# A change to a kernel

A Trainium2 kernel in raw Bass. Each change is traced through the code before it is run; then its result is given, and at the end why.

## The inputs

From the reference program:

~~~python
kernel_name = 'mk_prb_d1_jaxref_r4_40b166'
_drawn_inputs = setup_inputs
def setup_inputs(seed: int=0):
    np.random.seed(seed)
    _w = jnp.asarray
    def _L0_attn_setup():
        import jax, jax.numpy as jnp
        import numpy as np
        import math
        FACTOR = 1
        key = jax.random.key(seed)
        x = jax.random.normal(key, (8, 128, 1024), dtype=jnp.float32)
        return {'x': x}
    _L0_attn_in = _L0_attn_setup()
    def _L0_ffn_setup():
        import jax, jax.numpy as jnp
        import numpy as np
        _TRIPLES = [(1, 2, 3), (1, 4, 5), (1, 7, 6), (2, 4, 6), (2, 5, 7), (3, 4, 7), (3, 6, 5)]
        def _oct_struct():
            S = np.zeros((8, 8, 8), np.float32)
            S[0, 0, 0] = 1.0
            for i in range(1, 8):
                S[0, i, i] = 1.0
                S[i, 0, i] = 1.0
                S[i, i, 0] = -1.0
            for a, b, c in _TRIPLES:
                for x, y, z in ((a, b, c), (b, c, a), (c, a, b)):
                    S[x, y, z] = 1.0
                    S[y, x, z] = -1.0
            return jnp.asarray(S)
        S_OCT = _oct_struct()
        N_EMBD = 1024
        HIDDEN = 2732
        def ternary_dequant(W):
            scale = jnp.mean(jnp.abs(W))
            Wq = scale * jnp.clip(jnp.round(W / scale), -1.0, 1.0)
            return W + jax.lax.stop_gradient(Wq - W)
        def oct_ternary_linear(xp, W):
            Wq = ternary_dequant(W)
            M = jnp.einsum('jik,jod->koid', S_OCT, Wq)
            return jnp.einsum('...id,koid->...ko', xp, M)
        key = jax.random.key(seed)
        k1, k2, k3, k4 = jax.random.split(key, 4)
        B, T = (2, 512)
        d8, h8 = (N_EMBD // 8, HIDDEN // 8)
        std_in = 1.0 / np.sqrt(N_EMBD)
        std_h = 1.0 / np.sqrt(HIDDEN)
        return {'x': jax.random.normal(k1, (B, T, N_EMBD), jnp.float32), 'w_gate': jax.random.normal(k2, (8, h8, d8), jnp.float32) * std_in, 'w_up': jax.random.normal(k3, (8, h8, d8), jnp.float32) * std_in, 'w_down': jax.random.normal(k4, (8, d8, h8), jnp.float32) * std_h}
    _L0_ffn_in = _L0_ffn_setup()
    _d = {'L0_attn_x': _L0_attn_in['x'], 'L0_ffn_w_gate': _L0_ffn_in['w_gate'], 'L0_ffn_w_up': _L0_ffn_in['w_up'], 'L0_ffn_w_down': _L0_ffn_in['w_down']}
    _x0 = _d['L0_attn_x']
    _d['L0_attn_x'] = jax.random.normal(jax.random.fold_in(jax.random.key(seed), 1), (1, 2048, 1024), dtype=_x0.dtype)
    del _x0
    return _d
def setup_inputs(seed=0):
    import zlib
    import numpy as np
    out = dict(_drawn_inputs(seed))
    spreads = {}
    factors = {}
    for name, (base, spread) in spreads.items():
        noise = np.random.default_rng([zlib.crc32(name.encode()), seed]).standard_normal(out[name].shape)
        drawn = base * np.exp(spread * noise) if base else spread * noise
        out[name] = jnp.asarray(drawn.astype(out[name].dtype))
    for name, factor in factors.items():
        out[name] = (out[name] * factor).astype(out[name].dtype)
    return out
~~~

## The kernel

This version passes the check below. Parts that the changes do not touch are left out, as marked.

~~~python
def octonion_ffn_attention_kernel(nc, x, w_gate, w_up, w_down, dft, lag, out):
    import concourse.bass as bass
    from concourse import mybir
    from contextlib import ExitStack
    F32, F16, I32 = mybir.dt.float32, mybir.dt.float16, mybir.dt.int32
    ALU, ACT, AX = mybir.AluOpType, mybir.ActivationFunctionType, mybir.AxisListType
    P = 128
    ROWS, D = x.shape
    NJ, HB, DB = w_gate.shape
    NC = 3
    CH = -(-HB // NC)
    WIDE = tuple(len(range(c, HB, NC)) for c in range(NC))
    T = 256
    NT = T // P
    G = ROWS // T
    NTILE = ROWS // P
    N_W = NJ * HB * DB
    EPS = 1e-5
    XS = 512.0
    HS = 2.0 ** -7
    POWER = 1.0 / 4096.0
    MARGIN = 112.0
    LAG_SCALE = 16.0
    NL = lag.shape[2]
    NQ = dft.shape[1]
    TOP = 6
    STEPS = 35
    UP_SPECTRAL = (((0, 0, 10), (0, 11, 12), (1, 1, 13), (1, 10, 11), (2, 4, 8), (2, 15, 14), (3, 5, 15), (3, 14, 9)),
                   ((0, 6, 12), (0, 7, 8), (1, 12, 13), (1, 13, 9), (2, 2, 14), (2, 3, 10), (3, 8, 15), (3, 9, 11)))
    UP_TERMS = (((0, 18, 1), (0, 19, 5), (1, 20, 3), (1, 23, 6), (2, 16, 2), (2, 21, 4), (3, 17, 7), (3, 22, 0)),
                ((0, 19, 1), (0, 20, 6), (1, 18, 4), (1, 23, 2), (2, 21, 0), (2, 22, 5), (3, 16, 7), (3, 17, 3)))
    DOWN_SPECTRAL = (((0, 2, 9), (0, 9, 13), (1, 3, 12), (1, 8, 8), (2, 6, 11), (2, 13, 15), (3, 7, 14), (3, 12, 10)),
                     ((0, 0, 15), (0, 11, 8), (1, 1, 9), (1, 10, 14), (2, 4, 13), (2, 15, 10), (3, 5, 11), (3, 14, 12)))
    DOWN_TERMS = (((0, 20, 2), (0, 23, 7), (1, 16, 1), (1, 17, 5), (2, 18, 3), (2, 21, 4), (3, 19, 6), (3, 22, 0)),
                  ((0, 21, 2), (0, 24, 4), (1, 19, 0), (1, 20, 7), (2, 22, 5), (2, 23, 1), (3, 18, 6), (3, 25, 3)))
    UP_EIGHTS = ((16, 0, 1, 1), (17, 1, 3, -1), (20, 4, 2, 1), (22, 6, 2, -1))
    DOWN_EIGHTS = ((16, 0, 4, 1), (20, 4, 2, -1), (22, 6, 2, 1), (24, 0, 2, -1))
    NS, NSD = 24, 26
    DIRECTS = 2
# ... lines 40 to 45 left out
    DIRECT = [[(k // 2, j, 4 * (i % 2) + i // 2, -sign if k == 6 else sign) for (j, i), (k, sign) in product.items() if k % 2 == Y] for Y in range(2)]
# ... lines 47 to 51 left out
    OPEN = len(opening)
    units = [u for u, _ in opening]
# ... lines 54 to 66 left out
    N = len(units)
# ... lines 68 to 74 left out
    def is_direct(u):
        return u[0] in "GU" and u[1] == 0 and u[2] < DIRECTS
    def rank(kinds, direct=(False, True)):
        return {u: i for i, u in enumerate(u for u in units if u[0] in kinds and is_direct(u) in direct)}
# ... lines 79 to 84 left out
    g_no, u_no, n_no = rank("G"), rank("U"), rank("N")
    LAST = len(u_no) - 1
# ... lines 87 to 121 left out
        _, g, c, Y = u
# ... lines 123 to 132 left out
    with ctx:
        def sb(name, shape, dt):
            return ctx.enter_context(nc.sbuf_tensor(name, shape, dt))
        def sem(name):
            return ctx.enter_context(nc.semaphore(name))
# ... lines 138 to 142 left out
        hx = sb("hx", [P, 4, 4, T], F32)
# ... lines 144 to 146 left out
        xr = sb("xr", [P, NT, D], F32)
# ... lines 148 to 156 left out
        few = sb("few", [P, 24], F32)
# ... lines 158 to 162 left out
        sm = sb("sm", [P, NTILE], F32)
# ... lines 164 to 197 left out
        acc = ctx.enter_context(nc.psum_tensor("acc", [P, 4, 2, 512], F32))
        def bank_pair(n, rows=P):
            return acc[0:rows, bank[n], :, :]
        x_in = [sem(f"x_in{t}") for t in range(NT)]; zx_in = [sem(f"zx_in{t}") for t in range(NT)]
# ... lines 202 to 221 left out
        def operand(g, c, t, form, level):
            rows = slice(0, WIDE[c])
            if (g, c) == (G - 1, NC - 1):
                return xop[rows, G % 2, form, level, P * t:P * (t + 1)]
            return hop[rows, halves[g, c][t], form, level, :]
        def last_operands(t, first, level):
            return xop[0:CH, G % 2, first:first + 4, level, P * t:P * (t + 1)]
        def half_of(g, c, first, level):
            if (g, c) == (G - 1, NC - 1):
                return by_tile(xop[0:CH, G % 2, first:first + 4, level, :])
            a, b = halves[g, c]
            return hop[0:CH, a:b + 1:b - a, first:first + 4, level, :]
        def by_tile(a):
            return a.rearrange("p i (b t) -> p b i t", t=P)
        last_h = bank_pair(place["U", G - 1, NC - 1, 1], CH).rearrange("p b (i t) -> p (b i) t", t=T)
        last_sums = bank_pair(place["N", G - 1, 1], CH).rearrange("p b (i t) -> p (b i) t", t=T)
        @block.sync
        def _(sp):
            for t in range(NT):
                sp.dma_start(xr[:, t, :], x_rows[t, :, :]).then_inc(x_in[t], 16)
            sp.wait_ge(row_zero, 1)
            for lo, hi in ((96, 112), (112, 113)):
# ... lines 244 to 259 left out
            def load_x(g):
                sp.wait_ge(x_mm, x_no["X", g - 1, 1] + 1)
                sp.wait_ge(dot_done, NT * g)
                for t in range(NT):
                    sp.dma_start(xr[:, t, :], x_rows[NT * g + t, :, :]).then_inc(x_in[t], 16)
            load_x(1)
            load_x(2)
# ... lines 267 to 288 left out
        def _(pe):
            pe.wait_ge(const_done, 2)
            def bank_free(u):
# ... lines 292 to 294 left out
                elif kind == "U":
                    pe.wait_ge(h_done, u_no[u] + 1)
                elif kind == "N":
                    pe.wait_ge(out_done, n_no[u] + 1)
# ... lines 299 to 308 left out
            def take_banks(u):
                if owner[u]:
                    bank_free(owner[u])
            def sums_ready(u):
                t = ("T", "GU".index(u[0]), u[2])
                if t == ("T", 0, 0):
                    pe.wait_ge(first_slots, 1)
                else:
                    pe.wait_ge(slots_done, slots_no[t] + 1)
            def eights_ready(u):
                pe.wait_ge(eights_done, eights_no["T", "GU".index(u[0]), u[2]] + 1)
# ... lines 320 to 361 left out
            def idle_work(k):
                for _ in range(k):
                    nc.tensor.transpose(acc[:, 3, 1, 0:P], ident[:, :], ident[:, :])
            def x_unit(u):
                take_banks(u)
                pe.wait_ge(norm_done, NT * u[1] + NT)
                for i in range(4):
                    for t in range(NT):
                        j = 2 * i + u[2]
                        last = nc.tensor.transpose(acc[:, bank[place[u]], i // 2, T * (i % 2) + P * t:T * (i % 2) + P * (t + 1)],
                                                   xr[:, t, DB * j:DB * (j + 1)], ident[:, :])
                last.then_inc(x_mm, 1)
            def spectrum(u):
                take_banks(u)
                if u[1] == 0:
                    pe.wait_ge(tab_in, 32)
                pe.wait_ge(fold_done, u[1] + 1)
                pe.wait_ge(xhs_done, x_no["X", u[1], 0] + 1)
                for m in range(NQ):
                    for q in range(NQ):
                        fold = xop[:, u[1] % 2, 9, 0, :] if q == 0 else fold1[:, :]
                        last = nc.tensor.matmul(acc[:, bank[place[u]], 0, T * m:T * (m + 1)], dft_sb[:, q, P * m:P * (m + 1)], fold,
                                                start=m == 0 and q == 0, stop=m == NQ - 1 and q == NQ - 1)
                last.then_inc(dft_mm, 1)
            def lags(u):
                pe.wait_ge(power_done, f_no[u] + 1)
                for t in range(NT):
                    for m in range(NQ):
                        last = nc.tensor.matmul(acc[:, bank[place[u]], 1, NL * t:NL * (t + 1)], pw[:, m, P * t:P * (t + 1)], lag_sb[:, m, :],
                                                start=t == 0 and m == 0, stop=t == NT - 1 and m == NQ - 1)
                last.then_inc(lag_mm, 1)
# ... lines 393 to 409 left out
            def total(m, u):
                pe.wait_ge(abs_done[m], 3 if m == 0 else 1)
                nc.tensor.matmul(acc[:, bank[place[u]], 0, P - 4:P], ones[:, :], asum[:, m, :], start=True, stop=True).then_inc(total_mm, 1)
            def down(n, u, which, chunks=range(NC), banks=(0, 1)):
                _, g, t = u
                table = DOWN_SPECTRAL if which == 0 else DOWN_TERMS
                seen = set()
                for c in chunks:
                    if which == 0:
                        pe.wait_ge(h_ready, min(u_no["U", g, c, 1] + 1, LAST))
                        if u_no["U", g, c, 1] == LAST:
                            pe.wait_ge(tail_ready, t + 1)
                    for Y in range(2):
                        for i, (s, slot, form) in enumerate(table[Y]):
                            for level in range(2) if s // 2 in banks else ():
                                at = T * (s % 2) + P * Y
                                last = nc.tensor.matmul(acc[:, bank[n], s // 2, at:at + P], operand(g, c, t, form, level),
                                                        wd[0:WIDE[c], slot, c, :], start=which == 0 and c == 0 and s // 2 not in seen,
                                                        stop=c == NC - 1 and Y == 1 and i % 4 == 3 and level == 1, skip_group_check=which == 1)
                                seen.add(s // 2)
                if u == ("N", G - 1, 1) and banks == (1,):
                    last.then_inc(half_mm, 1)
                elif NC - 1 in chunks and (1 in banks or which == 1 and u == ("N", G - 1, 1)):
                    last.then_inc(spec_mm if which == 0 else term_mm, 1)
            idle_work(62)
# ... lines 435 to 467 left out
            direct(("G", 0, 1, 1), 0)
            weights(("T", 2, 1))
            direct(("G", 0, 1, 1), 1)
            direct(("U", 0, 1, 0), 0)
            weights(("T", 2, 2))
            direct(("U", 0, 1, 0), 1)
            direct(("U", 0, 1, 1), 0)
            direct(("U", 0, 1, 1), 1)
            def second_half(v, banks=(0, 1)):
                if v[0] in "GU":
                    if v[3] == 0 and v[1:3] in ((0, 2), (1, 0), (1, 1)):
                        eights_ready(v)
                    pe.wait_ge(y_done, 4 * quad_no[v] + 4)
                    gate_up(place[v], v, 1)
                elif v[0] == "N":
                    pe.wait_ge(y_done, 4 * quad_no[v] + 4)
                    down(place[v], v, 1, banks=banks)
            for n in range(OPEN, N + 2):
                at = inner.get(units[n]) if n < N else None
                if at == "f":
                    second_half(units[n - 2])
                if n < N:
                    u = units[n]
                    kind = u[0]
                    if kind in "GUNR":
                        take_banks(u)
                    if kind in "GU":
                        if u[3] == 0 and u[1:3] in ((0, 2), (1, 0), (1, 1)):
                            sums_ready(u)
                        if kind == "G" and u[1] and u[2:] == (0, 0):
                            pe.wait_ge(x_ready, 2 * u[1] + 2)
                        gate_up(n, u, 0)
                    elif kind == "N":
                        if u == ("N", 0, 0):
                            pe.wait_ge(slots_done, len(slots_no))
                            pe.wait_ge(eights_done, eights_no["T", 2, 2] + 1)
                        if u[1] < G - 1:
                            down(n, u, 0)
                        elif u[2] == 0:
                            down(n, u, 0, (0, 1))
                            pe.wait_ge(tail_ready, NT)
                            down(n + 1, units[n + 1], 0, (0,))
                            down(n, u, 0, (2,))
                        else:
                            down(n, u, 0, (1, 2))
                    elif kind == "X":
                        x_unit(u)
                    elif kind == "F":
                        spectrum(u)
                    elif kind == "R":
                        pe.wait_ge(flag_sum, 1)
                        nc.tensor.matmul(acc[:, bank[n], 0, 0:1], ones[:, :], fs[:, :], start=True, stop=True).then_inc(flag_mm, 1)
                if at == "next":
                    lags(units[n - 1])
                if at == "x":
                    second_half(units[n - 2], (0,))
                elif at == "gate":
                    second_half(units[n - 3], (1,))
                    second_half(units[n - 2])
                elif n >= 2 and units[n - 2] == ("N", G - 1, 1):
                    second_half(units[n - 2], (1,))
                    second_half(units[n - 2], (0,))
                elif at != "f" and n >= OPEN + 2:
                    second_half(units[n - 2])
                if n in lags_at:
                    lags(lags_at[n])
        @block.scalar
        def _(act):
            act.wait_ge(const_done, 2)
            nc.scalar.activation(junk[:, 0:1], ones[:, 0:1], ACT.Silu).then_inc(table_in, 1)
            act.wait_ge(table_in, 1)
            def dump(g):
                return pk[:, :, :, :].rearrange("p a i t -> p (a i t)") if g == 2 else junk[:, :]
            def row_sum(g, t):
                k = NT * g + t
                act.wait_ge(x_in[t], 16 * (g + 1))
                act.wait_ge(sum_done, k - 1)
                act.wait_ge(var_done, NT * g)
                if g == 2:
                    act.wait_ge(l1_done, 16)
                nc.scalar.activation(dump(g), xr[:, t, :], ACT.Copy, accum_out=sm[:, k:k + 1]).then_inc(sum_done, 1)
                if t == NT - 1:
                    act.wait_ge(sum_done, k)
                    nc.scalar.activation(nm[:, NT * g:NT * g + NT], sm[:, NT * g:NT * g + NT], ACT.Copy, scale=-1.0 / D).then_inc(mean_done, 1)
            def row_var(g, t):
                k = NT * g + t
                if g:
                    act.wait_ge(mean_done, g)
                    act.wait_ge(sum_done, NT * g + 1)
                else:
                    act.wait_ge((first_mean, second_mean)[t], 1)
                if k:
                    act.wait_ge(var_done, k)
                nc.scalar.activation(dump(g), xr[:, t, :], ACT.Square, bias=nm[:, k:k + 1], accum_out=vr[:, k:k + 1]).then_inc(var_done, 1)
            def normalise(g, t):
                k = NT * g + t
                act.wait_ge(ln_done, g + 1)
                nc.scalar.activation(xr[:, t, :], xr[:, t, :], ACT.Identity, bias=nmrs[:, k:k + 1], scale=rs[:, k:k + 1]).then_inc(norm_done, 1)
            def absolute(m):
                act.wait_ge(w_in[m], 64 if m < 2 else 16)
                act.wait_ge(zeroed, 1)
                whole = NJ * NC * DB
                if m == 0:
                    act.wait_ge(gate_rest, 16)
                    most = whole // 4 * 3
                    nc.scalar.activation(abs_junk[0:CH, most:whole], stage[0][0:CH, most:whole], ACT.Abs, accum_out=asum[0:CH, 0, 2:3]).then_inc(abs_done[0], 1)
                elif m == 1:
                    act.wait_ge(abs_done[0], 3)
                    nc.scalar.activation(abs_junk[0:CH, 0:whole], stage[1][0:CH, :], ACT.Abs, accum_out=asum[0:CH, 1, 0:1]).then_inc(abs_done[1], 1)
                else:
                    act.wait_ge(abs_done[1], 1)
# ... lines 579 to 596 left out
            def negate(u):
                _, m, c = u
                act.wait_ge(tern_done, 2 * t_no[u] + 2)
                if u == ("T", 1, 1):
                    act.wait_ge(var_done, 2 * NT)
                nc.scalar.activation(negated[m, c][:, :, 0:WIDE[c]], (wg, wu)[m][:, c, 2 * NJ:3 * NJ, 0:WIDE[c]], ACT.Copy, scale=-1.0).then_inc(neg_done, 1)
            def eights(u):
# ... lines 604 to 606 left out
                if u == ("T", 0, 0):
                    act.wait_ge(first_pairs, 1)
                elif m < 2:
                    act.wait_ge(pairs_done, slots_no[u] + 1)
                if m < 2 and c < DIRECTS:
# ... lines 612 to 636 left out
            def x_high(u):
                act.wait_ge(x_mm, x_no[u] + 1)
                nc.scalar.activation(xop[:, u[1] % 2, 4 * u[2]:4 * u[2] + 4, 0, :], bank_pair(place[u]).rearrange("p b (i t) -> p (b i) t", t=T),
                                     ACT.Copy, scale=XS).then_inc(xhi_done, 1)
            def x_sums_high(u):
                act.wait_ge(y_done, 4 * quad_no[u] + 4)
                nc.scalar.activation(xop[:, u[1] % 2, NJ + 4 * u[2]:NJ + 4 * u[2] + 4, 0, :],
                                     bank_pair(place[u]).rearrange("p b (i t) -> p (b i) t", t=T), ACT.Copy).then_inc(xhs_done, 1)
            def power(u):
                act.wait_ge(dft_mm, f_no[u] + 1)
                nc.scalar.activation(pw[:, :, :].rearrange("p m t -> p (m t)"), acc[:, bank[place[u]], 0, :], ACT.Square, scale=POWER).then_inc(power_done, 1)
            def silu(u):
# ... lines 649 to 652 left out
                if m >= 4:
                    act.wait_ge(h_free, m - 3)
                if m == 0:
                    act.wait_ge(scales_done, 1)
                if u[3] == 0:
                    nc.scalar.activation(hx[0:CH, m % 4, 0:3, :], four[:, 0:3, :], ACT.Silu, scale=pos[0:CH, :])
                    nc.scalar.activation(hx[0:CH, m % 4, 3, :], four[:, 3, :], ACT.Silu, scale=neg[0:CH, :]).then_inc(silu_done, 1)
                else:
                    nc.scalar.activation(hx[0:CH, m % 4, :, :], four, ACT.Silu, scale=pos[0:CH, :]).then_inc(silu_done, 1)
            def h_high(u):
                _, g, c, Y = u
# ... lines 664 to 672 left out
                for v in free_after[g, c]:
                    act.wait_ge(term_mm, prod_no[v] + 1)
                nc.scalar.activation(half_of(g, c, 4 * Y, 0), by_tile(h), ACT.Copy).then_inc(hhi_done, 1)
            def h_sums_high(u):
                _, g, c, Y = u
                m = u_no[u]
                if m < LAST:
                    act.wait_ge(hs_done, 2 * m + 2)
                    sums = hs[:, 0:4, :]
                else:
                    act.wait_ge(tail_sum, 2)
                    sums = last_sums
                nc.scalar.activation(half_of(g, c, NJ + 4 * Y, 0), by_tile(sums), ACT.Copy).then_inc(hhs_done if m < LAST else tail_high, 1)
            act.wait_ge(x_in[0], 16)
            nc.scalar.activation(junk[:, :], xr[:, 0, :], ACT.Copy, accum_out=sm[:, 0:1]).then_inc(sum_done, 1)
            act.wait_ge(sum_done, 1)
            nc.scalar.activation(nm[:, 0:1], sm[:, 0:1], ACT.Copy, scale=-1.0 / D).then_inc(first_mean, 1)
# ... lines 690 to 747 left out
            eights(("T", 0, 1))
            for n in range(OPEN, N + 8):
                if n in norm_at:
                    normalise(norm_at[n], 0)
# ... lines 752 to 766 left out
                if 2 <= n < N and units[n - 2] == ("U", G - 1, NC - 1, 1):
                    for b in range(2):
                        act.wait_ge(tail_mult, b + 1)
                        nc.scalar.activation(hx[0:CH, LAST % 4, 2 * b + 1, :], last_h[:, 2 * b + 1, :], ACT.Copy).then_inc(tail_odd, 1)
                if n < N:
                    u = units[n]
# ... lines 773 to 775 left out
                        x_high(u)
                    if u[0] == "F":
                        power(u)
                if n in x_sums:
                    x_sums_high(x_sums[n])
                if n in silu_at:
                    silu(silu_at[n])
                if n == OPEN + 1:
                    eights(("T", 1, 1))
                if n in sum_at:
                    row_sum(sum_at[n], 0)
                    row_sum(sum_at[n], 1)
                if n in var_at:
                    row_var(*var_at[n])
            act.wait_ge(flag_done, 1)
            rows_left = act.value_load(flag[0:1, 0:1])
            with act.If(rows_left > 0):
                act.wait_ge(out_st, 16 * NTILE + 16)
                with act.Fori(0, NTILE) as n:
                    act.dma_start(slow_x[:, :], x[bass.ds(P * n, P), :]).then_inc(s_sem["x_in"], 16)
                    act.dma_start(slow_out[:, :], out[bass.ds(P * n, P), :]).then_inc(s_sem["x_in"], 16)
                    act.wait_ge(s_sem["ex_in"], n + 1)
                    nc.scalar.activation(slow_w[:, :], slow_corr[:, :], ACT.Exp, bias=slow_neg[:, :]).then_inc(s_sem["act"], 1)
                    act.wait_ge(s_sem["ob"], n + 1)
                    act.dma_start(out[bass.ds(P * n, P), :], slow_out[:, :]).then_inc(s_sem["st"], 16)
                    act.wait_ge(s_sem["st"], 16 * n + 16)
                    act.nop()
            act.nop()
        @block.vector
        def _(dve):
            count = [0]
            def link(ins):
                count[0] += 1
                ins.then_inc(chain, 1)
                dve.wait_ge(chain, count[0])
            nc.vector.memset(asum[:, :, :], 0.0).then_inc(zeroed, 1)
            for wm in (wg, wu):
                nc.vector.memset(wm[:, :, :, WIDE[2]:P], 0.0).then_inc(padded, 1)
            dve.wait_ge(padded, 2)
            dve.wait_ge(zeroed, 1)
            def thresholds(m, u):
                dve.wait_ge(total_mm, m + 1)
                nc.vector.tensor_reduce(tot[:, m:m + 1], acc[:, bank[place[u]], 0, P - 4:P], AX.X, ALU.add).then_inc(total_read, 1)
                dve.wait_ge(total_read, m + 1)
                nc.vector.tensor_scalar_mul(thr[:, m:m + 1], tot[:, m:m + 1], 0.5 / N_W).then_inc(thr_done[m], 1)
                dve.wait_ge(thr_done[m], 1)
            def up_scales():
                nc.vector.tensor_scalar_mul(gsc[:, :], thr[:, 0:1], 0.5 / XS)
                nc.vector.tensor_scalar_mul(ngsc[:, :], thr[:, 0:1], -0.5 / XS)
                nc.vector.tensor_scalar_mul(gsc4[:, :], thr[:, 0:1], 2.0 / XS)
                nc.vector.tensor_scalar_mul(ngsc4[:, :], thr[:, 0:1], -2.0 / XS)
                link(nc.vector.reciprocal(hsc[:, :], thr[:, 0:1]))
                nc.vector.tensor_scalar_mul(nhsc[:, :], hsc[:, :], -HS / (8.0 * XS))
                nc.vector.tensor_scalar_mul(hsc4[:, :], hsc[:, :], HS / (2.0 * XS))
                link(nc.vector.tensor_scalar_mul(nhsc4[:, :], hsc[:, :], -HS / (2.0 * XS)))
                nc.vector.tensor_scalar_mul(hsc[:, :], hsc[:, :], HS / (8.0 * XS)).then_inc(scales_done, 1)
                dve.wait_ge(scales_done, 1)
            def out_scales():
                link(nc.vector.tensor_scalar(osc[:, :], thr[:, 0:1], thr[:, 1:2], 2.0 / HS, ALU.mult, ALU.mult))
                link(nc.vector.tensor_tensor(osc[:, :], osc[:, :], thr[:, 2:3], ALU.mult))
                link(nc.vector.tensor_scalar_mul(nosc[:, :], osc[:, :], -1.0))
            def weights_of(u):
                _, m, c = u
                rows, cols = (P, WIDE[c]) if m < 2 else (WIDE[c], DB)
                return rows, cols, (wg, wu)[m][:, c, 2 * NJ:3 * NJ, 0:cols] if m < 2 else wt[t_no[u] % 2][0:rows, :, 0:cols]
            def ternary(u):
                _, m, c = u
                k, n = t_no[u], place[u]
                rows, cols, val = weights_of(u)
                for b in range(2):
                    dve.wait_ge(sign_done, 2 * k + b + 1)
                    nc.vector.scalar_tensor_tensor(val[:, 4 * b:4 * b + 4, :],
                                                   acc[0:rows, bank[n], b, :].rearrange("p (j d) -> p j d", j=4)[:, :, 0:cols],
                                                   thr[0:rows, m:m + 1], wt[k % 2][0:rows, 4 * b:4 * b + 4, 0:cols], ALU.is_gt, ALU.min).then_inc(tern_done, 1)
            def weight_slots(u):
# ... lines 851 to 860 left out
                nc.vector.tensor_tensor(s[:, 0:3:2, :, :], two[:, :, 0, :, :], two[:, :, 1, :, :], ALU.add)
                nc.vector.tensor_tensor(s[:, 1:4:2, :, :], two[:, :, 0, :, :], two[:, :, 1, :, :], ALU.subtract).then_inc(pairs_done, 1)
                dve.wait_ge(pairs_done, i + 1)
                for op, (a, alu) in enumerate(((0, ALU.add), (0, ALU.subtract), (1, ALU.add), (1, ALU.subtract))):
                    if m < 2:
                        dst = (wg, wu)[m][:, c, 4 * op:4 * op + 4, 0:cols].rearrange("p (b v) d -> p b v d", b=2)
# ... lines 867 to 870 left out
            def dot(g, t):
                k = NT * g + t
                dve.wait_ge(norm_done, NT * g + NT)
                if k:
                    dve.wait_ge(dot_done, k)
                nc.vector.scalar_tensor_tensor(dj[:, :], xr[:, t, 0:D // 2], 1.0, xr[:, t, D // 2:D], ALU.mult, ALU.mult,
                                               accum_out=dots[:, k:k + 1]).then_inc(dot_done, 1)
            def bound():
                dve.wait_ge(bound_done, G)
                dve.wait_ge(ln_done, G)
                dve.wait_ge(dot_done, NTILE)
                link(nc.vector.tensor_tensor(hb[:, :], rs[:, :], rs[:, :], ALU.mult))
                link(nc.vector.tensor_scalar(hb[:, :], hb[:, :], -LAG_SCALE * D * EPS, LAG_SCALE * D, ALU.mult, ALU.add))
                link(nc.vector.scalar_tensor_tensor(hb[:, :], dots[:, :], -2.0 * LAG_SCALE, hb[:, :], ALU.mult, ALU.add))
                link(nc.vector.tensor_tensor(hb[:, :], hb[:, :], dmin[:, :], ALU.min))
                link(nc.vector.tensor_scalar(hb[:, :], hb[:, :], MARGIN * LAG_SCALE, None, ALU.is_lt))
                nc.vector.tensor_reduce(fs[:, :], hb[:, :], AX.X, ALU.add).then_inc(flag_sum, 1)
            def quad_parts(n, u):
                kind, q = u[0], quad_no[u]
                pair = bank_pair(n, P if kind in "NX" else CH)
                rows = pair.shape[0]
                four = [pair[:, i // 2, T * (i % 2):T * (i % 2 + 1)] for i in range(4)]
                odd = [pk[0:rows, q % 2, i, :] for i in range(2)]
                room = [bd[0:rows, q % 2, i, :] for i in range(2)]
                return four, odd, room
            def first_adds(n, u):
# ... lines 897 to 903 left out
                if kind == "X":
                    nc.vector.scalar_tensor_tensor(b, p2, XS, o3, ALU.mult, ALU.add).then_inc(l1_done, 1)
                    dve.wait_ge(xlo_done, x_no[u] + 1)
                    nc.vector.scalar_tensor_tensor(p1, p0, XS, o1, ALU.mult, ALU.subtract).then_inc(l1_done, 1)
                    nc.vector.scalar_tensor_tensor(d, p2, XS, o3, ALU.mult, ALU.subtract).then_inc(l1_done, 1)
                    dve.wait_ge(l1_done, 4 * q + 2)
                    nc.vector.scalar_tensor_tensor(p0, p0, XS, o1, ALU.mult, ALU.add).then_inc(l1_done, 1)
                else:
                    nc.vector.tensor_tensor(b, p2, o3, ALU.add).then_inc(l1_done, 1)
                    nc.vector.tensor_tensor(p1, p0, o1, ALU.subtract).then_inc(l1_done, 1)
                    nc.vector.tensor_tensor(d, p2, o3, ALU.subtract).then_inc(l1_done, 1)
                    dve.wait_ge(l1_done, 4 * q + 2)
                    nc.vector.tensor_tensor(p0, p0, o1, ALU.add).then_inc(l1_done, 1)
            def second_adds(n, u):
# ... lines 918 to 924 left out
                if kind == "N":
                    nc.vector.tensor_tensor(p3, p1, d, ALU.subtract).then_inc(y_done, 1)
                    dve.wait_ge(l1_done, 4 * q + 4)
                    nc.vector.tensor_tensor(p2, p0, b, ALU.subtract).then_inc(y_done, 1)
                    dve.wait_ge(y_done, 4 * q + 1)
                    nc.vector.tensor_tensor(p1, p1, d, ALU.add).then_inc(y_done, 1)
# ... lines 931 to 942 left out
                elif u[3] == 0:
                    nc.vector.scalar_tensor_tensor(p3, p1, -1.0, d, ALU.mult, ALU.subtract).then_inc(y_done, 1)
                    dve.wait_ge(l1_done, 4 * q + 4)
                    nc.vector.scalar_tensor_tensor(p2, p0, -1.0, b, ALU.mult, ALU.subtract).then_inc(y_done, 1)
                    dve.wait_ge(y_done, 4 * q + 1)
                    nc.vector.scalar_tensor_tensor(p1, p1, -1.0, d, ALU.mult, ALU.add).then_inc(y_done, 1)
                    dve.wait_ge(y_done, 4 * q + 2)
                    nc.vector.scalar_tensor_tensor(p0, p0, -1.0, b, ALU.mult, ALU.add).then_inc(y_done, 1)
                else:
# ... lines 952 to 954 left out
                    dve.wait_ge(y_done, 4 * q + 1)
                    nc.vector.tensor_tensor(p1, p1, d, ALU.subtract).then_inc(y_done, 1)
                    dve.wait_ge(y_done, 4 * q + 2)
                    nc.vector.tensor_tensor(p0, p0, b, ALU.subtract).then_inc(y_done, 1)
            def split_last(v):
                _, g, c, Y = v
# ... lines 961 to 965 left out
                nc.vector.tensor_tensor(last_sums[:, 0, :], last_h[:, 0, :], h[:, 1, :], ALU.add)
                nc.vector.tensor_tensor(last_sums[:, 1, :], last_h[:, 0, :], h[:, 1, :], ALU.subtract).then_inc(tail_pair, 1)
                dve.wait_ge(tail_mult, 2)
                dve.wait_ge(tail_odd, 2)
                nc.vector.tensor_tensor(h[:, 0, :], last_h[:, 2, :], h[:, 3, :], ALU.add)
                nc.vector.tensor_tensor(h[:, 2, :], last_h[:, 2, :], h[:, 3, :], ALU.subtract).then_inc(tail_pair, 1)
                dve.wait_ge(tail_pair, 2)
                nc.vector.tensor_tensor(last_sums[:, 2:4, :], last_sums[:, 0:2, :], h[:, 0:4:2, :], ALU.subtract).then_inc(tail_sum, 1)
                dve.wait_ge(tail_sum, 1)
                nc.vector.tensor_tensor(last_sums[:, 0:2, :], last_sums[:, 0:2, :], h[:, 0:4:2, :], ALU.add).then_inc(tail_sum, 1)
                dve.wait_ge(hhi_done, LAST + 1)
                for t in range(NT):
                    nc.vector.tensor_tensor(last_operands(t, 4 * Y, 1), last_h[:, :, P * t:P * (t + 1)], last_operands(t, 4 * Y, 0), ALU.subtract)
                dve.wait_ge(tail_high, 1)
                for t in range(NT):
                    nc.vector.tensor_tensor(last_operands(t, NJ + 4 * Y, 1), last_sums[:, :, P * t:P * (t + 1)],
                                            last_operands(t, NJ + 4 * Y, 0), ALU.subtract).then_inc(tail_ready, 1)
            def x_low(u):
                four = bank_pair(place[u]).rearrange("p b (i t) -> p (b i) t", t=T)
                at = 4 * u[2]
                dve.wait_ge(xhi_done, x_no[u] + 1)
                nc.vector.scalar_tensor_tensor(xop[:, u[1] % 2, at:at + 4, 1, :], four, XS, xop[:, u[1] % 2, at:at + 4, 0, :], ALU.mult, ALU.subtract).then_inc(xlo_done, 1)
            def x_adds(u):
                first_adds(place[u], u)
                second_adds(place[u], u)
            def x_sums_low(u):
                at = NJ + 4 * u[2]
                dve.wait_ge(xhs_done, x_no[u] + 1)
                nc.vector.tensor_tensor(xop[:, u[1] % 2, at:at + 4, 1, :], bank_pair(place[u]).rearrange("p b (i t) -> p (b i) t", t=T),
                                        xop[:, u[1] % 2, at:at + 4, 0, :], ALU.subtract).then_inc(x_ready, 1)
            def product(u):
                m = u_no[u]
                dve.wait_ge(term_mm, prod_no[u] + 1)
                dve.wait_ge(silu_done, m + 1)
                scale = ((hsc4, nhsc4) if is_direct(u) else (hsc, nhsc))[u[3]]
                nc.vector.scalar_tensor_tensor(hx[0:CH, m % 4, :, :], hx[0:CH, m % 4, :, :], scale[0:CH, :],
                                               bank_pair(place[u], CH).rearrange("p b (i t) -> p (b i) t", t=T), ALU.mult, ALU.mult).then_inc(h_done, 1)
            def least(u):
                dve.wait_ge(lag_mm, f_no[u] + 1)
                nc.vector.tensor_reduce(dmin[:, NT * u[1]:NT * u[1] + NT], acc[:, bank[place[u]], 1, :].rearrange("p (t l) -> p t l", t=NT),
                                        AX.X, ALU.min).then_inc(bound_done, 1)
            def output(v):
# ... lines 1008 to 1019 left out
                else:
                    dve.wait_ge(term_mm, prod_no[v] + 1)
                    nc.vector.scalar_tensor_tensor(res[:, 0:most], pair[:, 0:most], osc[:, :], res[:, 0:most], ALU.mult, ALU.add)
                    nc.vector.scalar_tensor_tensor(res[:, most:D], pair[:, most:D], nosc[:, :], res[:, most:D], ALU.mult, ALU.add).then_inc(out_done, 1)
            dve.wait_ge(x_in[1], 16)
            nc.vector.tensor_reduce(sm[:, 1:2], xr[:, 1, :], AX.X, ALU.add).then_inc(second_sum, 1)
            dve.wait_ge(second_sum, 1)
            nc.vector.tensor_scalar_mul(nm[:, 1:2], sm[:, 1:2], -1.0 / D).then_inc(second_mean, 1)
            dve.wait_ge(w_in[0], 64)
            half = NJ * NC * DB // 2
            nc.vector.tensor_reduce(asum[0:CH, 0, 0:1], stage[0][0:CH, 0:half], AX.X, ALU.add, apply_absolute_value=True).then_inc(abs_done[0], 1)
            dve.wait_ge(ln_done, 1)
            nc.vector.tensor_scalar(xr[:, 1, :], xr[:, 1, :], nm[:, 1:2], rs[:, 1:2], ALU.add, ALU.mult).then_inc(norm_done, 1)
            dve.wait_ge(gate_rest, 16)
            nc.vector.tensor_reduce(asum[0:CH, 0, 1:2], stage[0][0:CH, half:half + half // 2], AX.X, ALU.add, apply_absolute_value=True).then_inc(abs_done[0], 1)
            thresholds(0, ("T", 0, 0))
            x_low(("X", 0, 0))
# ... lines 1037 to 1044 left out
            dot(0, 1)
            thresholds(1, ("T", 1, 0))
            ternary(("T", 1, 0))
            ternary(("T", 0, 2))
            weight_slots(("T", 0, 2))
            ternary(("T", 1, 2))
            weight_slots(("T", 1, 0))
            weight_slots(("T", 1, 2))
            product(("U", 0, 0, 0))
            ternary(("T", 0, 1))
            weight_slots(("T", 0, 1))
            least(("F", 0))
            ternary(("T", 1, 1))
            thresholds(2, ("T", 1, 1))
            product(("U", 0, 0, 1))
            x_low(("X", 1, 0))
            x_adds(("X", 1, 0))
            ternary(("T", 2, 0))
            x_sums_low(("X", 1, 0))
            dot(1, 0)
            dot(1, 1)
            x_low(("X", 1, 1))
            x_adds(("X", 1, 1))
            ternary(("T", 2, 1))
            x_sums_low(("X", 1, 1))
            weight_slots(("T", 1, 1))
            weight_slots(("T", 2, 0))
            weight_slots(("T", 2, 1))
            ternary(("T", 2, 2))
            weight_slots(("T", 2, 2))
            product(("U", 0, 1, 0))
            out_scales()
            product(("U", 0, 1, 1))
            for n in range(OPEN, N + 2):
                u = units[n] if n < N else ("",)
                kind = u[0]
                if u == ("G", 1, 0, 0):
                    v = ("U", 0, 2, 0)
                    m = u_no[v]
                    dve.wait_ge(hhi_done, m + 1)
                    dve.wait_ge(h_free, m)
                    nc.vector.tensor_tensor(half_of(0, 2, 0, 1), by_tile(hx[0:CH, m % 4, :, :]), half_of(0, 2, 0, 0), ALU.subtract).then_inc(h_free, 1)
                if kind == "X":
                    x_low(u)
                if n in dot_at:
                    dot(dot_at[n], 0)
                    dot(dot_at[n], 1)
                at = inner.get(u)
                if u in quad_no:
                    first_adds(n, u)
                if kind == "X":
                    second_adds(n, u)
                if n in product_at and at != "gate":
                    v = product_at[n]
                    if u_no[v] < LAST:
                        product(v)
                    else:
                        dve.wait_ge(term_mm, prod_no[v] + 1)
                        dve.wait_ge(silu_done, LAST + 1)
                        split_last(v)
                v = units[n - 2] if n >= OPEN + 2 else ("",)
                if v[0] == "N" and at != "x":
                    output(v)
                elif v[0] == "F":
                    least(v)
                if at == "gate":
                    output(units[n - 3])
                if u in sums_no:
                    second_adds(n, u)
                if at == "gate":
                    product(product_at[n])
                if kind == "R":
                    dve.wait_ge(flag_mm, 1)
                    nc.vector.tensor_copy(flag[:, :], acc[:, bank[n], 0, 0:1]).then_inc(flag_done, 1)
                if n in x_sums:
                    x_sums_low(x_sums[n])
                if n == bound_at:
                    bound()
            dve.wait_ge(flag_done, 1)
            rows_left = dve.value_load(flag[0:1, 0:1])
            with dve.If(rows_left > 0):
                with dve.Fori(0, ROWS // P) as n:
                    step = [0]
                    def then(ins):
                        step[0] += 1
                        ins.then_inc(s_sem["dve"], 1)
                        dve.wait_ge(s_sem["dve"], STEPS * n + step[0])
                        dve.sem_inc(dve_tick, 1)
                    col = lambda i: slow_st[:, i:i + 1]
                    xx = slow_xx[:, 0:D]
                    dve.wait_ge(s_sem["x_in"], 32 * n + 32)
                    then(nc.vector.tensor_reduce(col(0), slow_x, AX.X, ALU.add))
                    then(nc.vector.tensor_scalar_mul(col(1), col(0), 1.0 / D))
                    then(nc.vector.tensor_scalar(slow_acc, slow_x, col(1), None, ALU.subtract))
                    then(nc.vector.scalar_tensor_tensor(slow_junk, slow_acc, 1.0, slow_acc, ALU.mult, ALU.mult, accum_out=col(2)))
                    then(nc.vector.tensor_scalar(col(3), col(2), 1.0 / D, EPS, ALU.mult, ALU.add))
# ... lines 1141 to 1176 left out
            dve.nop()
        @block.gpsimd
        def _(pool):
            for m in range(2):
                nc.gpsimd.memset(up_stage[m][96:CH, :, 2, :], 0.0).then_inc(row_zero, 1)
                pool.wait_ge(row_zero, m + 1)
            nc.gpsimd.memset(ident[:, :], 0.0).then_inc(pchain, 1)
            nc.gpsimd.memset(ones[:, :], 1.0).then_inc(const_done, 1)
            pool.wait_ge(pchain, 1)
            nc.gpsimd.affine_select(out=ident[:, :], in_=ident[:, :], compare_op=ALU.not_equal, fill=1.0, base=0,
                                    pattern=[[-1, P]], channel_multiplier=1).then_inc(const_done, 1)
            nc.gpsimd.memset(mh[:, :], -0.5).then_inc(pchain, 1)
            pool.wait_ge(pchain, 2)
            def rstd(g):
                two = slice(NT * g, NT * g + NT)
                pool.wait_ge(var_done, NT * g + NT)
                if g:
                    pool.wait_ge(ln_done, g)
                nc.gpsimd.tensor_scalar(vr[:, two], vr[:, two], 1.0 / D, EPS, ALU.mult, ALU.add).then_inc(newton, 1)
                pool.wait_ge(newton, 6 * g + 1)
                nc.gpsimd.tensor_tensor(r0[:, :], vr[:, two], mh[:, :], ALU.pow).then_inc(newton, 1)
                pool.wait_ge(newton, 6 * g + 2)
                nc.gpsimd.tensor_tensor(rr[:, :], r0[:, :], r0[:, :], ALU.mult).then_inc(newton, 1)
                pool.wait_ge(newton, 6 * g + 3)
                nc.gpsimd.tensor_tensor(rr[:, :], rr[:, :], vr[:, two], ALU.mult).then_inc(newton, 1)
                pool.wait_ge(newton, 6 * g + 4)
                nc.gpsimd.tensor_scalar(rr[:, :], rr[:, :], -0.5, 1.5, ALU.mult, ALU.add).then_inc(newton, 1)
                pool.wait_ge(newton, 6 * g + 5)
                nc.gpsimd.tensor_tensor(rs[:, two], r0[:, :], rr[:, :], ALU.mult).then_inc(newton, 1)
                pool.wait_ge(newton, 6 * g + 6)
                nc.gpsimd.tensor_tensor(nmrs[:, two], nm[:, two], rs[:, two], ALU.mult)
                nc.gpsimd.tensor_scalar_add(onep[:, two], rs[:, two], 1.0).then_inc(ln_done, 1)
            rstd(0)
            first = wg[:, 0, :, 0:WIDE[0]]
            two = first[:, 2 * NJ:3 * NJ, :].rearrange("p (b i v) d -> p b i v d", b=2, i=2)
            s = tt[1][:, :, :, 0:WIDE[0]]
            pool.wait_ge(tern_done, 2)
            nc.gpsimd.tensor_tensor(s[:, 0:3:2, :, :], two[:, :, 0, :, :], two[:, :, 1, :, :], ALU.add)
            nc.gpsimd.tensor_tensor(s[:, 1:4:2, :, :], two[:, :, 0, :, :], two[:, :, 1, :, :], ALU.subtract).then_inc(first_pairs, 1)
            pool.wait_ge(first_pairs, 1)
            for op, (a, alu) in enumerate(((0, ALU.add), (0, ALU.subtract), (1, ALU.add), (1, ALU.subtract))):
                last = nc.gpsimd.tensor_tensor(first[:, 4 * op:4 * op + 4, :].rearrange("p (b v) d -> p b v d", b=2),
                                               s[:, a:a + 1, :, :].broadcast_to([P, 2, 2, WIDE[0]]), s[:, 2:4, :, :], alu)
            last.then_inc(first_slots, 1)
            for u, m in u_no.items():
                if m == LAST:
                    break
                _, g, c, Y = u
                if m in rstd_at:
                    rstd(rstd_at[m])
                h = hx[0:CH, m % 4, :, :]
                pool.wait_ge(h_done, m + 1)
                if m == 0:
                    pool.wait_ge(slots_done, slots_no["T", 0, 1] + 1)
                if m:
                    pool.wait_ge(hs_done, 2 * m)
                nc.gpsimd.tensor_tensor(hs[:, 4:8:2, :], h[:, 0:4:2, :], h[:, 1:4:2, :], ALU.add)
                nc.gpsimd.tensor_tensor(hs[:, 5:8:2, :], h[:, 0:4:2, :], h[:, 1:4:2, :], ALU.subtract).then_inc(hpair_done, 1)
                pool.wait_ge(hpair_done, m + 1)
                if m:
                    pool.wait_ge(h_ready, m)
                nc.gpsimd.tensor_tensor(hs[:, 0:2, :], hs[:, 4:6, :], hs[:, 6:8, :], ALU.add).then_inc(hs_done, 1)
                nc.gpsimd.tensor_tensor(hs[:, 2:4, :], hs[:, 4:6, :], hs[:, 6:8, :], ALU.subtract).then_inc(hs_done, 1)
                if u == ("U", 0, 2, 0):
                    pool.wait_ge(h_free, m + 1)
                else:
                    pool.wait_ge(hhi_done, m + 1)
                    nc.gpsimd.tensor_tensor(half_of(g, c, 4 * Y, 1), by_tile(h), half_of(g, c, 4 * Y, 0), ALU.subtract).then_inc(h_free, 1)
                pool.wait_ge(hhs_done, m + 1)
                pool.wait_ge(hs_done, 2 * m + 2)
                nc.gpsimd.tensor_tensor(half_of(g, c, NJ + 4 * Y, 1), by_tile(hs[:, 0:4, :]), half_of(g, c, NJ + 4 * Y, 0), ALU.subtract).then_inc(h_ready, 1)
def kernel(L0_attn_x, L0_ffn_w_gate, L0_ffn_w_up, L0_ffn_w_down):
    import numpy as _np
    import concourse.bacc as _bacc
    from concourse import mybir as _mybir
    from concourse.bass_utils import run_bass_kernel_spmd as _run
    L, P = 1024, 128
    f = _np.arange(1, L // 4, 2)[None, :]
    t = _np.arange(L // 4)[:, None]
    angle = 2.0 * _np.pi * ((t * f) % 512) / 512.0
    dft = _np.concatenate([_np.cos(angle), _np.sin(angle)], axis=1).astype(_np.float16)
    dft = _np.ascontiguousarray(dft.reshape(2, P, 256).transpose(1, 0, 2))
    d = _np.arange(1, 257)[None, :]
    lag = 2.0 * (1.0 - _np.cos(2.0 * _np.pi * ((f.reshape(P, 1) * d) % 512) / 512.0))
    lag = _np.concatenate([lag, lag], axis=0).astype(_np.float16)
    lag = _np.ascontiguousarray(lag.reshape(2, P, 256).transpose(1, 0, 2))
    arrays = {
        "in_x": _np.ascontiguousarray(_np.asarray(L0_attn_x)[0]),
        "in_w_gate": _np.ascontiguousarray(L0_ffn_w_gate),
        "in_w_up": _np.ascontiguousarray(L0_ffn_w_up),
        "in_w_down": _np.ascontiguousarray(L0_ffn_w_down),
        "in_dft": dft,
        "in_lag": lag,
    }
    nc = _bacc.Bacc("TRN2", target_bir_lowering=False, num_devices=1)
    args = [nc.dram_tensor(n, a.shape, _mybir.dt.from_np(a.dtype), kind="ExternalInput").ap() for n, a in arrays.items()]
    out = nc.dram_tensor("out_y", (2048, L), _mybir.dt.float32, kind="ExternalOutput").ap()
    octonion_ffn_attention_kernel(nc, *args, out)
    r = _run(nc, [arrays], core_ids=[0])
    return r.results[0]["out_y"].reshape(1, 2048, L)
~~~

## The check

Each version is built for the chip and then run in the instruction-level simulator with its race detector on. The run must end, and the outputs must be finite and agree with the reference within bounds. A version can fail by a data race, a semaphore race, a deadlock, NaN or inf, wrong values, a read of memory that it has not written, or a refusal by the build. The simulator fills memory that was never written with NaN and refuses most reads of bytes that still belong to an earlier tile. The race detector takes semaphore waits and drains, with what follows from them, as order. Queue order serves between TensorE's matmuls and transposes, except in the row-tile case below; on another engine it does not order a compute instruction's write after an earlier compute instruction's read, whatever the distance. It also counts as data races, when nothing orders them, two engines on one PSUM bank and 32-partition quadrant, reads included; two matmuls from different row tiles of one tiling mode into one bank and quadrant; and two Pool instructions in which different Q7 cores both read or both write the same 16 partitions, the cores being counted from each operand's start partition. A wait on an engine's compute instruction covers its earlier compute instructions. Most reads of SBUF or PSUM bytes last written under another tensor's name are refused, padding included.

## Change 1, to the kernel above

~~~diff
--- before.py
+++ after.py
@@ -809,6 +809,8 @@
                 ins.then_inc(chain, 1)
                 dve.wait_ge(chain, count[0])
             nc.vector.memset(asum[:, :, :], 0.0).then_inc(zeroed, 1)
+            dve.wait_ge(x_in[0], 16)
+            nc.vector.bn_stats(few[:, 0:6], xr[:, 0, 0:512]).then_inc(second_sum, 1)
             for wm in (wg, wu):
                 nc.vector.memset(wm[:, :, :, WIDE[2]:P], 0.0).then_inc(padded, 1)
             dve.wait_ge(padded, 2)
~~~

### Trace

1. The diff has one hunk, at the head of the vector block. After the `asum` memset it adds two lines:
   - `dve.wait_ge(x_in[0], 16)`.
   - `nc.vector.bn_stats(few[:, 0:6], xr[:, 0, 0:512]).then_inc(second_sum, 1)`.

   It touches `few` columns 0 to 5 (shape `[P, 24]`, F32), a read of the first half of row tile 0 of `xr`, and the semaphores `x_in[0]` and `second_sum`. No PSUM bank is involved.

2. Can the new wait hang? `x_in[0]` is raised by the first sync DMA, `sp.dma_start(xr[:, t, :], x_rows[t, :, :]).then_inc(x_in[t], 16)` with t = 0. Nothing stands in front of that DMA on the queue, so the value reaches 16 unconditionally. The next raise comes from `load_x(1)`, behind `sp.wait_ge(dot_done, NT * g)`, that is 2. Those dots are vector instructions far below the added line. So only the first 16 can meet this wait, and it closes.

3. Is the operand legal and written? `xr[:, 0, 0:512]` is F32 in SBUF, 512 elements per partition, and the whole row tile has landed once the full 16 has arrived. Six output columns are the usual size of such a statistic, although the Trainium skill does not give that format. Input and output are both SBUF. No refusal shows here.

4. Can a later write of `xr[:, 0, :]` overtake the new read? The printed `normalise(g, t)` waits for `ln_done` at g + 1. `ln_done` comes from `rstd(0)`, which waits for `var_done` 2. The second variance needs `second_mean` 1, raised by the vector engine after `bn_stats`. A wait on that later vector instruction covers the earlier read, so the path is ordered. The ScalarE statistics of tile 0 only read it.

5. Does the write to `few[:, 0:6]` collide with another user? The lines that might slice `few` into named columns are left out, so its column users are unknown. Later vector users come behind `dve.wait_ge(padded, 2)`. The padded memsets follow `bn_stats` on the same engine, so that wait covers it. A column used early by another engine, if there is one, cannot be judged from the printed lines.

6. What does the extra raise do to `second_sum`? The printed code has two increments, both on the vector engine:
   - first, the new `bn_stats`, taking the value from 0 to 1;
   - later, `nc.vector.tensor_reduce(sm[:, 1:2], xr[:, 1, :], AX.X, ALU.add).then_inc(second_sum, 1)`, taking it from 1 to 2.

   The only printed wait is `dve.wait_ge(second_sum, 1)`, directly after the reduce, and its threshold is unchanged.

7. Which increment meets that wait? `dve.wait_ge(padded, 2)` covers `bn_stats`, so `second_sum` is already 1 before the reduce issues. The wait therefore passes at once, always through the first increment. The question of a semaphore race closes here: the two increments are ordered, and the value 1 belongs to exactly one of them.

8. What does that wait now protect? The next instruction is `nc.vector.tensor_scalar_mul(nm[:, 1:2], sm[:, 1:2], -1.0 / D).then_inc(second_mean, 1)`. It reads `sm[:, 1:2]`, which the reduce directly before it writes. Between the two stands only the wait that is already satisfied. No other wait or drain lies between them. On VectorE the pipeline flush between instructions is not a visibility fence: the Trainium skill reports that a `[P, 1]` statistic from `tensor_reduce`, used as the next op's per-partition scalar operand without a semaphore, is read stale in every trial. Here it is a tensor input, but the same-engine read after write still needs a completion wait. The write and the read of `sm[:, 1:2]` are unordered.

9. Does anything downstream restore the order? `second_mean` is raised by the reader itself, so waits on it come too late. `dve.wait_ge(w_in[0], 64)` also comes after the read. There is one trip only, so no later iteration changes the picture.

10. Weighing: the missing order between the reduce and the multiply exists on every schedule, since `second_sum` stands at 1 beforehand. A stale or never-written `sm` column is only a consequence of the same pair, and the detector reports the unordered access itself. A clash inside `few` would also be a data race, but it rests on unseen lines. No deadlock or refusal was found. The forecast is a data race on `sm[:, 1:2]` between the `tensor_reduce` and the `tensor_scalar_mul`.

Verdict before the run: it fails with a data race (chance of passing: 3 in 100).

### Result

The version failed with a data race.

~~~text
RaceCondition: Single-core race (core 0)
READ(sm) without proper synchronization with prior op WRITE(sm) which is DVE instruction #5, but this READ is only synchronized with DVE instructions through #4.
Prior Instruction I-8718 : DVE TensorReduce wait:S[x_in1]>=16 out=[dt.float32@sm_set+1:[[16, 128], [1, 1]]] in=[dt.float32@xr_set+1024:[[2048, 128], [1, 1024]]] op=AluOpType.add axis=AxisListType.X  update:S[second_sum]++1
Current Instruction I-8720 : DVE TensorScalarPtr wait:S[second_sum]>=1 out=[dt.float32@nm_set+1:[[16, 128], [1, 1]]] in=[dt.float32@sm_set+1:[[16, 128], [1, 1]], -0.0009765625] op0=AluOpType.mult reverse0=False op1=AluOpType.bypass reverse1=False apply_transpose=False is_tensor_scalar_addr=False is_scalar_tensor_tensor=False is_tensor_tensor_scan=False negate_second_output=False  update:S[second_mean]++1
~~~

## Trying a fix

Steps 7 and 8 found it: the message's `S[second_sum]>=1` on the `tensor_scalar_mul` reading `sm` covers DVE only through #4, while the `tensor_reduce` is #5. A repair must make that wait count both raises; the printed code has no other `second_sum` wait.

~~~diff
--- before.py
+++ after.py
@@ -1026,5 +1026,5 @@
             dve.wait_ge(x_in[1], 16)
             nc.vector.tensor_reduce(sm[:, 1:2], xr[:, 1, :], AX.X, ALU.add).then_inc(second_sum, 1)
-            dve.wait_ge(second_sum, 1)
+            dve.wait_ge(second_sum, 2)
             nc.vector.tensor_scalar_mul(nm[:, 1:2], sm[:, 1:2], -1.0 / D).then_inc(second_mean, 1)
             dve.wait_ge(w_in[0], 64)
~~~

The added `bn_stats` brings `second_sum` to 1 and the reduce brings it to 2, so a wait for 2 passes only once `sm[:, 1:2]` has been written. Both raises stand before the wait on one engine, hence no deadlock. What remains is a clash in `few[:, 0:6]` with a user in left-out lines, or an unprinted wait on `second_sum`; the later vector work at least follows the `padded` wait. Chance of passing: 88 in 100.

The patched version passed the check.

The pass confirms that the count of 2 orders the read of `sm[:, 1:2]` behind the reduce; the patched version was not run on a chip. The cover through #4 that the message gives comes from `dve.wait_ge(padded, 2)`; the wait of `second_sum` for 1 itself covers only the `bn_stats`, #2, and what stands before it. Counting both raises is not the only repair: with a semaphore of its own for the `bn_stats`, the wait for 1 would again need the reduce. The patch cures the fault and gives up nothing of the change: the `bn_stats` and its raise stay. The two doubts of the forecast, `few[:, 0:6]` and an unprinted wait on `second_sum`, rested on left-out lines, and the check found no fault in either.

## Why change 1 failed

A wait on a semaphore count orders a read behind a write only where the count cannot be reached without the raise of that write or of an instruction whose completion covers it. The message applies this rule to two instructions of one engine, and the Trainium skill's Vector engine page agrees: the flush between Vector instructions does not make a same-engine read after write safe. Before the change the wait for 1 protected the pair, because the reduce was the only printed increment.

A chip is exposed too. The page measured stale reads of a `tensor_reduce` statistic used as the next op's scalar operand. Here `sm[:, 1:2]` is a tensor input; the page also measured a `tensor_copy` that read the tail of a just-written tile stale, so corruption in this form is likely, but it was not run.

The trace in hindsight. The forecast was right, and steps 6, 7 and 8 decided it: they hold.

Step 5 left the users of `few` open, because their lines are left out. The failing run stopped at the `sm` pair and did not settle that; the patched version keeps the write to `few[:, 0:6]` and passes, so the check found no clash there. Step 3 rested on the usual size of the `bn_stats` output; the build accepted the instruction.

To carry over. When an added instruction raises a semaphore that is already in use, recount the threshold of every wait that the new raise can meet, on any engine: an unchanged `wait_ge` may be met by the new raise and stop covering the access that it was placed to wait for.
